# A change to a kernel

A Trainium2 kernel in raw Bass. Each change is traced through the code before it is run; then its result is given, and at the end why.

## The inputs

From the reference program:

~~~python
kernel_name = 'mk_gnn_resnorm_d4_gnn_r32_f7b516'
~~~

The reference program's inputs, by name, type and shape:

~~~text
x: float32 [50000, 128]
src: int32 [50000]
dst: int32 [50000]
edge_attr_3: float32 [50000, 3]
edge_attr_64: float32 [50000, 64]
edge_weight: float32 [50000]
L0_gnn_pool_w: float32 [128, 128]
L0_gnn_pool_b: float32 [128]
L0_gnn_lin_w: float32 [128, 128]
L0_gnn_lin_b: float32 [128]
L0_gnn_bias: float32 [128]
L1_gnn_Ws: float32 [4, 128, 128]
L1_gnn_bs: float32 [4, 128]
L1_gnn_gammas: float32 [4, 128]
L1_gnn_betas: float32 [4, 128]
L1_gnn_lin1_w: float32 [128, 128]
L1_gnn_lin1_b: float32 [128]
L2_gnn_W_up0: float32 [32, 32]
L2_gnn_W_up1: float32 [32, 32]
L2_gnn_mlp_w0: float32 [8, 64]
L2_gnn_mlp_b0: float32 [64]
L2_gnn_mlp_w1: float32 [64, 64]
L2_gnn_mlp_b1: float32 [64]
L2_gnn_mlp_w2: float32 [64, 128]
L2_gnn_mlp_b2: float32 [128]
L2_gnn_W_out0: float32 [64, 32]
L2_gnn_W_out1: float32 [64, 32]
L3_gnn_W1: float32 [64, 128]
L3_gnn_b1: float32 [128]
L3_gnn_W2: float32 [128, 128]
L3_gnn_b2: float32 [128]
~~~

## The kernel

This version passes the check below. Parts that the changes do not touch are left out, as marked.

~~~python
from contextlib import ExitStack
import concourse.bass as bass
from concourse import mybir
P = 128
D = 128
N = 50000
TILES = 392
NP = TILES * P
TPC = 4
CW = TPC * P
C = TILES // TPC
ROWS = NP + 2 * P
EXT = D + 2
LANES = 2
# ... lines 15 to 20 left out
I32 = mybir.dt.int32
# ... lines 22 to 27 left out
        self.sem = ctx.enter_context(nc.semaphore(name))
        self.base = 0
    def at(self, count):
        return count + self.base
RING = 4
class Chunk:
    def __init__(self, turn, lap):
        self.turn, self.lap = turn, lap
        self.k = RING * turn + lap
        self.slot = lap % 2
        self.round = RING // 2 * turn + lap // 2
# ... lines 39 to 44 stand in the diff
def paced(eng, step):
    for lap in range(RING):
        step(Chunk(0, lap))
    with eng.Fori(1, TURNS) as i:
        for lap in range(RING):
            step(Chunk(i, lap))
    for c in TAIL:
        step(c)
def skewed(eng, early, late):
    early(Chunk(0, 0))
    for lap in range(1, RING):
        early(Chunk(0, lap))
        late(Chunk(0, lap - 1))
    with eng.Fori(1, TURNS) as i:
        for lap in range(RING):
# ... lines 60 to 65 left out
def early_chunk(k, ring=2):
    return isinstance(k, int) and k < ring
def rows_of(table, k, width=D):
    return table[bass.ds(k * CW, CW), 0:width].rearrange("(t p) d -> p t d", p=P)
def build(nc, a, out):
    with ExitStack() as ctx:
        def sb(name, shape, dt=F32):
            return ctx.enter_context(nc.sbuf_tensor(name, shape, dt))
# ... lines 74 to 99 left out
        pos_i = sb("pos_i", [P, TILES], I32)
# ... lines 101 to 105 left out
        ident = sb("ident", [P, P])
# ... lines 107 to 110 left out
        lane = sb("lane", [P, 1])
# ... lines 112 to 128 left out
        h2s = sb("h2s", [64, 2, CW])
# ... lines 130 to 132 left out
        gat = sb("gat", [P, RING, TPC, EXT])
        idx = sb("idx", [P, RING, TPC], I32)
        xin = sb("xin", [P, 2, CW])
        brd = sb("brd", [P, 2, CW])
        sca = sb("sca", [P, 2, CW])
        tmp = sb("tmp", [P, 2, CW])
        res = sb("res", [P, 2, TPC, EXT])
        dev = sb("dev", [P, 2, 2, CW])
        sml = sb("sml", [P, 2, 64])
        scn = sb("scn", [P, 2, CW])
        row1 = sb("row1", [1, 2, CW])
# ... lines 144 to 150 stand in the diff
        got = [signal(f"got{i}") for i in range(RING)]
        idx_ready = signal("idx_ready")
        ld = [signal(f"ld{i}") for i in range(2)]
        stored = [signal(f"stored{i}") for i in range(2)]
# ... lines 155 to 157 left out
        pe_t = signal("pe_t")
# ... lines 159 to 161 left out
        act_r = signal("act_r")
# ... lines 163 to 165 left out
        x_a = signal("x_a")
        x_b = signal("x_b")
        x_c = signal("x_c")
        x_d = signal("x_d")
        x_e = signal("x_e")
        x_f = signal("x_f")
        zeroed = signal("zeroed")
        act_e = signal("act_e")
        x_g = signal("x_g")
        x_h = signal("x_h")
        x_i = signal("x_i")
        x_j = signal("x_j")
        lanes = [signal(f"lane{i}") for i in range(LANES)]
        sort_load, sort_key, sort_got, sort_put, sort_tile, sort_step, sort_run, sort_sum, sort_move = (
            signal("sort_" + name) for name in ("load", "key", "got", "put", "tile", "step", "run", "sum", "move"))
        turn = {e: ctx.enter_context(nc.semaphore(f"turn_{e}")) for e in ("pool", "dve", "act", "pe", "sp")}
# ... lines 182 to 188 left out
        def hold(eng, name):
            eng.sem_inc(turn[name], 1)
        def first(k):
            return isinstance(k, int) and k == 0
        def pool_ready(pool, c, index, freed, per=1):
            if not early_chunk(c.k, RING):
                pool.wait_ge(freed.sem, freed.at(per * (c.k - RING + 1)))
                hold(pool, "pool")
            pool.tensor_copy(idx[:, c.lap, :], index[:, bass.ds(c.k * TPC, TPC)]).then_inc(idx_ready.sem, 1)
# ... lines 198 to 211 left out
        def wait_got(eng, c):
            eng.wait_ge(got[c.lap].sem, got[c.lap].at(16 * TPC * c.turn + 16 * TPC))
        def wait_loads(eng, slot, n, each):
            eng.wait_ge(ld[slot].sem, ld[slot].at(16 * each * n + 16 * each))
        def tiles(ap):
            return ap.rearrange("p (t d) -> p t d", t=TPC)
        with nc.Block() as block:
            @block.gpsimd
            def _(pool):
# ... lines 221 to 224 left out
                for m, op, step, mult in ((ident, ALU.not_equal, -1, 1), (below, ALU.is_ge, 1, -1),
                                          (above, ALU.is_ge, -1, 1)):
                    pool.affine_select(out=m[:], in_=m[:], compare_op=op, fill=1.0, base=0,
                                       pattern=[[step, P]], channel_multiplier=mult).then_inc(pool_link.sem, 1)
                pool.tensor_copy(lane[:], idx[:, 0, 0:1]).then_inc(pool_link.sem, 1)
# ... lines 230 to 297 left out
        with nc.Block() as block:
            @block.gpsimd
            def _(pool):
                pool.wait_ge(dve_link.sem, f_base)
                flag = pool.value_load(unsorted, min_val=0, max_val=1)
                with pool.If(flag > 0):
# ... lines 304 to 306 left out
                    with pool.Fori(0, TILES) as t:
                        pool.dma_start(keys, a["dst_row"][bass.ds(t * P + 1, P)].partition_broadcast(P))\
                            .then_inc(sort_load.sem, 16)
                        pool.tensor_copy(key_of, dst_i[:, bass.ds(t, 1)]).then_inc(sort_key.sem, 1)
# ... lines 311 to 504 left out
        pe_t.base = 3
# ... lines 506 to 557 left out
        hot = lrg[:, 0:4096].bitcast(BF16).rearrange("p (s t q v) -> p s t q v", s=2, t=TPC, q=4)
        iota_i = lrg[:, 4096:4352].bitcast(I32)
        iota_b = lrg[:, 4352:4480].bitcast(BF16)
        key_i = lrg[:, 4480:4480 + 4 * TILES].bitcast(I32).rearrange("p (q t) -> p q t", q=4)
        key_f = lrg[:, 6048:6048 + 4 * TILES].rearrange("p (q t) -> p q t", q=4)
# ... lines 563 to 565 left out
        with nc.Block() as block:
# ... lines 567 to 583 left out
            def _(pe):
                for b in (6, 7):
                    pe.matmul(ps[b][:], zer[0:1, 0:P], zer[0:1, :], start=True, stop=False, skip_group_check=True)
                def turn_rows(c):
# ... lines 588 to 594 left out
                    mm.then_inc(pe_t.sem, 1)
                def out_rows(c):
                    k, slot, n = c.k, c.slot, c.round
                    pe.wait_ge(dve_s.sem, dve_s.at(k + 1))
                    if not early_chunk(k):
                        pe.wait_ge(act_r.sem, act_r.at(k - 1))
# ... lines 601 to 607 left out
                def late(c):
# ... lines 609 to 615 left out
                    pe.wait_ge(x_i.sem, x_i.at(16 * k + 16))
# ... lines 617 to 624 left out
                    mm.then_inc(x_g.sem, 1)
# ... lines 626 to 634 left out
                pe.wait_ge(act_r.sem, act_r.at(C))
# ... lines 636 to 640 left out
            def _(act):
                def evacuate(c):
                    k, slot, n = c.k, c.slot, c.round
                    act.wait_ge(pe_t.sem, pe_t.at(k + 1))
# ... lines 645 to 647 left out
                    act.activation(xin[:, slot, :], ps[slot][:], ACT.Copy).then_inc(act_x.sem, 1)
# ... lines 649 to 656 left out
                def finish(c):
# ... lines 658 to 662 left out
                    act.activation(res[:, slot, :, 0:D], tiles(ps[4 + slot][:]), ACT.Copy).then_inc(act_r.sem, 1)
                    act.wait_ge(act_r.sem, act_r.at(k + 1))
                    hold(act, "act")
                    act.dma_start(rows_of(t_agg, k), res[:, slot, :, 0:D]).then_inc(stored[slot].sem, 16)
# ... lines 667 to 680 left out
                for s in range(2):
                    act.wait_ge(stored[s].sem, stored[s].at(8 * C))
            @block.vector
            def _(dve):
# ... lines 685 to 689 left out
                                                          ALU.arith_shift_right))
                link(dve, dve_link, dve.tensor_copy(key_f[:], key_i[:]))
                dve.wait_ge(pool_link.sem, i_base + 1)
# ... lines 693 to 698 stand in the diff
                        dve.wait_ge(dve_s.sem, dve_s.at(k))
                    hold(dve, "dve")
                    dve.tensor_tensor(tmp[:, 0, :], sca[:, slot, :], brd[:, slot, :], ALU.mult).then_inc(x_b.sem, 1)
                    dve.wait_ge(x_b.sem, x_b.at(k + 1))
                    dve.wait_ge(x_c.sem, x_c.at(k + 1))
                    if not early_chunk(k):
                        dve.wait_ge(pe_o.sem, pe_o.at(k - 1))
                    hold(dve, "dve")
# ... lines 707 to 719 stand in the diff
                link(dve, dve_link, dve.tensor_scalar(cs, ps[6][:], 1.0, None, ALU.max))
                link(dve, dve_link, dve.tensor_copy(cd, ps[7][:]))
                link(dve, dve_link, dve.memset(t5, 1.0))
                for h in range(2):
                    link(dve, dve_link, dve.tensor_tensor_scan(
                        ep[:, h * 256:(h + 1) * 256], t5[:, 0:256], cd[:, h * 256:(h + 1) * 256], 0.0,
                        ALU.mult, ALU.add))
                link(dve, x_h, dve.tensor_copy(sml[:, 0, 0:2], ep[:, 255:512:256]))
                dve.wait_ge(pe_s.sem, h_base + 1)
                link(dve, dve_link, dve.tensor_copy(sml[:, 0, 2:4], ps[3][:, 0:2]))
                for h in range(2):
                    link(dve, dve_link, dve.tensor_scalar(ep[:, h * 256:(h + 1) * 256], ep[:, h * 256:(h + 1) * 256],
                                                          sml[:, 0, 2 + h:3 + h], -float(NP), ALU.add, ALU.add))
# ... lines 733 to 752 left out
        chunkwise(x_i, per=16)
        chunkwise(pe_t, pe_o, x_a, x_b, x_c, act_x, act_q, act_r, dve_s)
        chunkwise(*ld, *stored, per=8)
        def node_pass(base_rows, agg, stores, extend=False, lanes_in=None):
# ... lines 757 to 760 left out
            with nc.Block() as block:
# ... lines 762 to 766 left out
                def _(sp):
                    def load(c):
# ... lines 769 to 772 left out
                        if lanes_in:
                            for l, table in enumerate(lanes_in):
                                sp.dma_start(tiles(wide[:, slot, l, :]), rows_of(table, k)).then_inc(ld[slot].sem, 16)
                        else:
                            sp.dma_start(tiles(brd[:, slot, :]), rows_of(base_rows, k)).then_inc(ld[slot].sem, 16)
                    paced(sp, load)
                @block.vector
                def _(dve):
                    def stats(c):
# ... lines 782 to 785 left out
                        if not early_chunk(k):
                            dve.wait_ge(act_r.sem, act_r.at(k - 1))
# ... lines 788 to 791 left out
                        else:
                            dve.tensor_tensor(tiles(sca[:, slot, :]), gat[:, c.lap, :, 0:D], tiles(brd[:, slot, :]),
                                              ALU.add).then_inc(x_a.sem, 1)
# ... lines 795 to 804 left out
                    def scales(c):
# ... lines 806 to 808 left out
                        dve.reciprocal(sml[:, slot, 36:40], sml[:, slot, 32:36]).then_inc(x_f.sem, 1)
# ... lines 810 to 816 left out
                def _(act):
# ... lines 818 to 823 left out
                    def normalise(c):
# ... lines 825 to 832 left out
                        for t in range(TPC):
                            op = act.activation(res[:, slot, t, 0:D], sca[:, slot, t * P:(t + 1) * P], ACT.Identity,
                                                bias=sml[:, slot, 40 + t:41 + t], scale=sml[:, slot, 36 + t:37 + t])
                        op.then_inc(act_r.sem, 1)
                        act.wait_ge(act_r.sem, act_r.at(k + 1))
# ... lines 838 to 842 left out
                    for s in range(2):
                        act.wait_ge(stored[s].sem, stored[s].at(8 * C * len(stores)))
# ... lines 845 to 851 left out
        def gcn_pass(l):
            table = t_x1e if l == 0 else t_h[l - 1]
            radial = l == 1
            loads = 1 if l == 0 else 3 if radial else 2
            acc = lrg[:, 0:2 * CW]
            saves = 2 if l == 0 or radial else 1
            freed = x_a if l == 0 else pe_t
            p_base = pe_o.base
            with nc.Block() as block:
# ... lines 861 to 867 left out
                def _(sp):
                    def load(c):
# ... lines 870 to 876 left out
                        sp.dma_start(sq9[:, slot, :], r_sq[:, bass.ds(k * CW, CW)]).then_inc(ld[slot].sem, 16)
                        if radial:
                            sp.dma_start(embs[:, slot, :], r_emb[:, bass.ds(k * CW, CW)]).then_inc(ld[slot].sem, 16)
                        if l:
                            sp.dma_start(brd[:, slot, :], r_ns.rearrange("t p -> (t p)")[bass.ds(k * CW, CW)]
                                         .partition_broadcast(P)).then_inc(ld[slot].sem, 16)
                    paced(sp, load)
                @block.tensor
                def _(pe):
                    def turn_rows(c):
# ... lines 887 to 896 stand in the diff
                        else:
                            wait_got(pe, c)
                        if not early_chunk(k):
                            pe.wait_ge(act_x.sem, act_x.at(k - 1))
                            if l == 0:
# ... lines 902 to 908 stand in the diff
                            mm = pe.transpose(ps[slot][:, t * P:(t + 1) * P], rows_in, ident[:])
                        mm.then_inc(pe_t.sem, 1)
                    def late(c):
# ... lines 912 to 921 stand in the diff
                        if not early_chunk(k):
                            pe.wait_ge(act_r.sem, act_r.at(k - 1))
                        hold(pe, "pe")
                        for t in range(TPC):
                            pe.matmul(ps[4 + slot][:, t * P:(t + 1) * P], scn[:, slot, t * P:(t + 1) * P],
                                      gcn_w[:, l, :], start=True, stop=False)
                            mm = pe.matmul(ps[4 + slot][:, t * P:(t + 1) * P], sq9[:, slot, t * P:(t + 1) * P],
                                           bias9[:, l, :], start=False, stop=True)
# ... lines 930 to 935 stand in the diff
                                           ones[:, 0:1], start=(t == 0), stop=(t == TPC - 1))
                    mm.then_inc(x_f.sem, 1)
                @block.scalar
                def _(act):
                    def evacuate(c):
                        k, slot, n = c.k, c.slot, c.round
                        if radial:
                            act.wait_ge(x_d.sem, x_d.at(k + 1))
# ... lines 944 to 950 stand in the diff
                            act.wait_ge((dve_s if l == 0 else x_b).sem, (dve_s if l == 0 else x_b).at(k - 1))
                            if l == 0:
# ... lines 953 to 959 stand in the diff
                            act.dma_start(r_ns[bass.ds(k * TPC, TPC), :], nst[:, slot, :]).then_inc(stored[slot].sem, 16)
                            act.activation(xin[:, slot, :], ps[slot][:], ACT.Copy).then_inc(act_x.sem, 1)
                        else:
                            act.activation(xin[:, slot, :], ps[slot][:], ACT.Relu, bias=aff[:, l - 1, 1:2],
                                           scale=aff[:, l - 1, 0:1]).then_inc(act_x.sem, 1)
                    def square(c):
                        k, slot, n = c.k, c.slot, c.round
                        act.wait_ge(x_g.sem, x_g.at(k + 1))
                        if not early_chunk(k):
                            act.wait_ge(pe_s.sem, pe_s.at(k - 1))
                        hold(act, "act")
# ... lines 971 to 976 stand in the diff
                        if not early_chunk(k):
                            act.wait_ge(stored[slot].sem, stored[slot].at(16 * saves * n))
                            act.wait_ge(dve_d.sem, dve_d.at(k - 1))
                        hold(act, "act")
                        for t in range(TPC):
                            op = act.activation(res[:, slot, t, 0:D], ps[4 + slot][:, t * P:(t + 1) * P], ACT.Relu,
                                                scale=ndst[:, bass.ds(k * TPC + t, 1)])
                        op.then_inc(act_r.sem, 1)
                        act.wait_ge(act_r.sem, act_r.at(k + 1))
# ... lines 986 to 995 stand in the diff
                    if l < LANES:
                        act.dma_start(t_acc[l][NP:ROWS, :].rearrange("(p r) d -> p (r d)", p=P), zer[:, 0:2 * D])\
                           .then_inc(loaded.sem, 16)
                    skewed(act, evacuate, late)
                    square(LAST)
                    if l < LANES:
                        act.wait_ge(loaded.sem, loaded.at(16))
                    for s in range(2):
                        act.wait_ge(stored[s].sem, stored[s].at(8 * saves * C))
                    act.wait_ge(x_e.sem, x_e.at(1))
                    act.activation(sml[:, 1, 4:5], sml[:, 1, 3:4], ACT.Sqrt, bias=epsc[:, 0:1])\
# ... lines 1007 to 1025 stand in the diff
                        if not early_chunk(k):
                            dve.wait_ge(pe_o.sem, pe_o.at(k - 1))
                        if not first(k):
                            dve.wait_ge(dve_s.sem, dve_s.at(k))
                        hold(dve, "dve")
                        if l:
                            dve.tensor_tensor(tmp[:, slot, :], xin[:, slot, :], brd[:, slot, :], ALU.mult)\
# ... lines 1033 to 1035 left out
                        dve.tensor_tensor_scan(scn[:, slot, :], mask[:, bass.ds(k * CW, CW)],
                                               (tmp if l else xin)[:, slot, :],
                                               0.0 if first(k) else scn[:, 1 - slot, CW - 1:CW],
                                               ALU.mult, ALU.add).then_inc(dve_s.sem, 1)
                    def deviate(c):
                        k, slot, n = c.k, c.slot, c.round
                        dve.wait_ge(act_r.sem, act_r.at(k + 1))
# ... lines 1043 to 1050 left out
                        dve.tensor_tensor(tiles(dev[:, slot, 0, :]), tiles(dev[:, slot, 0, :]),
                                          ends[:, bass.ds(k * TPC, TPC)].unsqueeze(2).to_broadcast([P, TPC, D]),
                                          ALU.mult).then_inc(x_g.sem, 1)
                        if not first(k):
                            gather_sums(c.before)
                    def gather_sums(c):
                        k, slot = c.k, c.slot
                        dve.wait_ge(act_q.sem, act_q.at(k + 1))
                        if first(k):
                            dve.wait_ge(x_h.sem, x_h.at(1))
                        else:
                            dve.wait_ge(pe_s.sem, pe_s.at(k))
                        hold(dve, "dve")
# ... lines 1064 to 1069 stand in the diff
                    m = sml[:, 1, :]
                    link(dve, dve_link, dve.tensor_scalar(m[:, 0:2], ps[6][:, 0:2], 1.0 / N, None, ALU.mult))
                    link(dve, dve_link, dve.tensor_tensor(m[:, 2:3], m[:, 0:1], m[:, 0:1], ALU.mult))
# ... lines 1073 to 1075 left out
                    link(dve, dve_link, dve.tensor_tensor(aff[:, l, 0:1], m[:, 5:6], w["gamT"][:, l:l + 1], ALU.mult))
                    link(dve, dve_link, dve.tensor_scalar(m[:, 6:7], w["bsT"][:, l:l + 1], 0.0, m[:, 0:1],
                                                          ALU.max, ALU.add))
                    link(dve, dve_link, dve.tensor_tensor(m[:, 7:8], m[:, 6:7], aff[:, l, 0:1], ALU.mult))
# ... lines 1080 to 1101 left out
        with nc.Block() as block:
            @block.sync
            def _(sp):
                def load(c):
                    k, slot, n = c.k, c.slot, c.round
                    if not early_chunk(k):
                        sp.wait_ge(pe_t.sem, pe_t.at(L1 * (k - 1)))
# ... lines 1109 to 1113 left out
            def _(pe):
                def turn_rows(c):
                    k, slot, n = c.k, c.slot, c.round
                    wait_loads(pe, slot, n, L1)
                    for l in range(L1):
# ... lines 1119 to 1123 left out
                        mm.then_inc(pe_t.sem, 1)
                def late(c):
                    k, slot, n = c.k, c.slot, c.round
                    pe.wait_ge(dve_s.sem, dve_s.at(k + 1))
                    if not early_chunk(k):
                        pe.wait_ge(act_r.sem, act_r.at(k - 1))
# ... lines 1130 to 1138 left out
            def _(act):
                def normed(c):
                    k, slot, n = c.k, c.slot, c.round
                    for l in range(L1):
                        act.wait_ge(pe_t.sem, pe_t.at(L1 * k + l + 1))
                        if l == 0 and not early_chunk(k):
                            act.wait_ge(x_a.sem, x_a.at(2 * (k - 1)))
                        hold(act, "act")
                        act.activation(hfm[:, slot, l, :], ps[l][:], ACT.Relu, bias=aff[:, l, 1:2],
                                       scale=aff[:, l, 0:1]).then_inc(act_x.sem, 1)
                def finish(c):
# ... lines 1150 to 1154 left out
                    act.activation(res[:, slot, :, 0:D], tiles(ps[4 + slot][:]), ACT.Relu).then_inc(act_r.sem, 1)
                    act.wait_ge(act_r.sem, act_r.at(k + 1))
                    hold(act, "act")
                    act.dma_start(rows_of(t_agg, k), res[:, slot, :, 0:D]).then_inc(stored[slot].sem, 16)
                skewed(act, normed, finish)
                for s in range(2):
                    act.wait_ge(stored[s].sem, stored[s].at(8 * C))
# ... lines 1162 to 1182 left out
        chunkwise(x_a, per=2)
# ... lines 1184 to 1191 left out
        with nc.Block() as block:
# ... lines 1193 to 1196 left out
            def _(sp):
                def load(c):
# ... lines 1199 to 1204 left out
                    sp.dma_start(h2s[:, slot, :], r_h2[:, bass.ds(k * CW, CW)]).then_inc(ld[slot].sem, 16)
                    for c in range(4):
                        sp.dma_start(brd[32 * c:32 * c + 32, slot, :],
                                     r_y[c, bass.ds(k * CW, CW)].partition_broadcast(32)).then_inc(ld[slot].sem, 16)
                paced(sp, load)
            @block.tensor
            def _(pe):
                def early(c):
# ... lines 1213 to 1219 left out
                    mm.then_inc(pe_t.sem, 1)
                def out_rows(c):
                    k, slot, n = c.k, c.slot, c.round
                    pe.wait_ge(dve_s.sem, dve_s.at(2 * k + 2))
                    if not first(k):
                        pe.wait_ge(act_r.sem, act_r.at(k))
# ... lines 1226 to 1232 left out
                def late(c):
                    k, slot, n = c.k, c.slot, c.round
                    pe.wait_ge(act_x.sem, act_x.at(k + 1))
                    if not first(k):
                        pe.wait_ge(x_d.sem, x_d.at(k))
# ... lines 1238 to 1245 left out
                    pe.matmul(ps[4][:], w["mlp_w2A"][:], h2s[:, slot, :], start=True, stop=True).then_inc(pe_s.sem, 1)
                    pe.matmul(ps[6][:], w["w_ss"][:], xin[:, slot, :], start=True, stop=True).then_inc(x_a.sem, 1)
                    pe.matmul(ps[5][:], w["mlp_w2B"][:], h2s[:, slot, :], start=True, stop=True).then_inc(pe_s.sem, 1)
                    pe.wait_ge(x_b.sem, x_b.at(k + 1))
                    hold(pe, "pe")
                    pe.matmul(ps[7][:], w["w_dot"][:], vy, start=False, stop=True,
                              skip_group_check=True).then_inc(zeroed.sem, 1)
# ... lines 1253 to 1257 left out
            def _(act):
                def early(c):
                    k, slot, n = c.k, c.slot, c.round
                    act.wait_ge(pe_t.sem, pe_t.at(k + 1))
# ... lines 1262 to 1264 left out
                    act.activation(xin[:, slot, :], ps[slot][:], ACT.Copy).then_inc(act_x.sem, 1)
                def finish(c):
# ... lines 1267 to 1271 left out
                    act.activation(res[:, slot, :, 0:D], tiles(ps[3][:]), ACT.Copy,
                                   scale=1.0 / (32.0 ** 0.5 * 8.0 * 16.0)).then_inc(act_r.sem, 1)
                    act.wait_ge(act_r.sem, act_r.at(k + 1))
                    hold(act, "act")
                    act.dma_start(rows_of(t_agg, k), res[:, slot, :, 0:D]).then_inc(stored[slot].sem, 16)
                def late(c):
# ... lines 1278 to 1282 left out
                    act.activation(wA, ps[4][:], ACT.Identity, bias=w["mlp_b2A"][:, 0:1]).then_inc(dve_d.sem, 1)
                    act.wait_ge(pe_s.sem, pe_s.at(2 * k + 2))
                    if not first(k):
                        act.wait_ge(x_d.sem, x_d.at(k))
                    hold(act, "act")
                    act.activation(wB, ps[5][:], ACT.Identity, bias=w["mlp_b2B"][:, 0:1]).then_inc(dve_d.sem, 1)
# ... lines 1289 to 1292 left out
                for s in range(2):
                    act.wait_ge(stored[s].sem, stored[s].at(8 * C))
            @block.vector
            def _(dve):
                def step(c):
# ... lines 1298 to 1300 left out
                    if not first(k):
                        dve.wait_ge(zeroed.sem, zeroed.at(k))
                    hold(dve, "dve")
                    dve.tensor_tensor(vy, ps[7][:], brd[:, slot, :], ALU.mult).then_inc(x_b.sem, 1)
# ... lines 1305 to 1309 left out
                    dve.tensor_tensor(mA, ps[6][:], wA, ALU.mult).then_inc(act_e.sem, 1)
                    dve.wait_ge(act_e.sem, act_e.at(k + 1))
                    hold(dve, "dve")
                    dve.tensor_tensor(mA, mA, brd[:, slot, :], ALU.mult).then_inc(x_c.sem, 1)
# ... lines 1314 to 1318 left out
                    dve.tensor_tensor_scan(sA[slot], here, mA, 0.0 if first(k) else sA[1 - slot][:, CW - 1:CW],
                                           ALU.mult, ALU.add).then_inc(dve_s.sem, 1)
                    dve.wait_ge(zeroed.sem, zeroed.at(k + 1))
                    dve.wait_ge(dve_d.sem, dve_d.at(2 * k + 2))
                    hold(dve, "dve")
                    dve.tensor_tensor(mB, ps[7][:], wB, ALU.mult).then_inc(x_d.sem, 1)
                    dve.wait_ge(x_d.sem, x_d.at(k + 1))
                    hold(dve, "dve")
                    dve.tensor_tensor_scan(sB[slot], here, mB, 0.0 if first(k) else sB[1 - slot][:, CW - 1:CW],
                                           ALU.mult, ALU.add).then_inc(dve_s.sem, 1)
                paced(dve, step)
        gathered()
        chunkwise(pe_t, pe_o, x_b, x_c, x_d, act_x, act_r, act_e, zeroed)
        chunkwise(x_a, pe_s, dve_d, dve_s, per=2)
# ... lines 1333 to 1347 stand in the diff
            @block.gpsimd
            def _(pool):
                def scatter(c):
                    k, slot = c.k, c.slot
                    pool.wait_ge(act_r.sem, act_r.at(k + 1))
                    pool.wait_ge(x_d.sem, x_d.at(k + 1))
# ... lines 1354 to 1356 left out
                def scatter_tile(c, t):
                    lane, lap = t % LANES, t // LANES
                    if not (first(c.k) and lap == 0):
# ... lines 1360 to 1367 stand in the diff
                    pool_ready(pool, c, dst_i, x_b)
                    pool.wait_ge(act_r.sem, act_r.at(b.k + 1))
                    pool.wait_ge(x_d.sem, x_d.at(b.k + 1))
# ... lines 1371 to 1374 left out
                for lap in range(2):
                    pool_gather(pool, Chunk(0, lap), t_x3, dst_i, D, x_b)
                for lap in range(2, RING):
                    ahead(Chunk(0, lap))
                with pool.Fori(1, TURNS) as i:
                    for lap in range(RING):
                        ahead(Chunk(i, lap))
# ... lines 1382 to 1385 left out
                for lane in range(LANES):
                    pool.wait_ge(lanes[lane].sem, lanes[lane].at(16 * TPC // LANES * C))
            @block.sync
            def _(sp):
                def load(c):
                    k, slot, n = c.k, c.slot, c.round
                    if not early_chunk(k):
                        sp.wait_ge(pe_t.sem, pe_t.at(k - 1))
# ... lines 1394 to 1396 left out
                    sp.dma_start(att[:, slot, :], a["edge_attr"][:, bass.ds(k * CW, CW)]).then_inc(ld[slot].sem, 16)
# ... lines 1398 to 1401 left out
            def _(pe):
                def filt1(c):
# ... lines 1404 to 1408 left out
                    pe.matmul(ps[slot][:], w["W1"][:], att[:, slot, :], start=True, stop=True).then_inc(pe_t.sem, 1)
                def dedupe(c):
# ... lines 1411 to 1413 left out
                    if not early_chunk(k):
                        pe.wait_ge(act_r.sem, act_r.at(k - 1))
# ... lines 1416 to 1420 left out
                def late(c):
                    k, slot, n = c.k, c.slot, c.round
                    pe.wait_ge(x_e.sem, x_e.at(k + 1))
                    if not early_chunk(k):
                        pe.wait_ge(x_i.sem, x_i.at(k - 1))
# ... lines 1426 to 1432 left out
                    if not first(k):
                        dedupe(c.before)
                skewed(pe, filt1, late)
                dedupe(LAST)
            @block.scalar
            def _(act):
                def soft1(c):
                    k, slot, n = c.k, c.slot, c.round
                    act.wait_ge(x_g.sem, x_g.at(k + 1))
# ... lines 1442 to 1444 left out
                    hold(act, "act")
                    act.activation(f1[slot], f1[slot], ACT.Ln, bias=half[:, 0:1], scale=0.5).then_inc(act_x.sem, 1)
# ... lines 1447 to 1457 stand in the diff
                        summed(c.before)
                    act.wait_ge(x_h.sem, x_h.at(k + 1))
# ... lines 1460 to 1463 left out
                    act.activation(f2[slot], f2[slot], ACT.Ln, bias=half[:, 0:1], scale=0.5).then_inc(x_f.sem, 1)
                act.preload_act_table_set("natural_log_exp_and_others")
                skewed(act, soft1, late)
                summed(LAST)
            @block.vector
            def _(dve):
                link(dve, dve_link, dve.tensor_copy(src_f, esrc_i[:]))
                link(dve, dve_link, dve.tensor_scalar(away, src_f, -1.0, lane[:, 0:1], ALU.mult, ALU.add))
                link(dve, dve_link, dve.tensor_scalar(sml[:, 0, 63:64], w["b1"][:], -LOG2, None, ALU.add))
                def early(c):
                    k, slot, n = c.k, c.slot, c.round
                    dve.wait_ge(pe_t.sem, pe_t.at(k + 1))
# ... lines 1476 to 1478 left out
                    dve.tensor_scalar(f1[slot], ps[slot][:], w["b1"][:, 0:1], 40.0, ALU.add, ALU.min)\
                       .then_inc(x_g.sem, 1)
# ... lines 1481 to 1483 left out
                    if not first(k):
                        dve.wait_ge(x_d.sem, x_d.at(k))
                    hold(dve, "dve")
                    dve.tensor_tensor(tiles(eqs[slot]), tiles(srow[slot]),
                                      esrc_i[:, bass.ds(k * TPC, TPC)].unsqueeze(2).to_broadcast([P, TPC, P]),
                                      ALU.is_equal).then_inc(x_a.sem, 1)
                    dve.wait_ge(x_a.sem, x_a.at(k + 1))
                    hold(dve, "dve")
                    dve.tensor_tensor(tiles(eqb), tiles(eqs[slot]), below[:].unsqueeze(1).to_broadcast([P, TPC, P]),
                                      ALU.mult).then_inc(x_c.sem, 1)
                    dve.wait_ge(x_c.sem, x_c.at(4 * k + 1))
                    hold(dve, "dve")
                    dve.tensor_reduce(sml[:, slot, 0:TPC], tiles(eqb), AX, ALU.max).then_inc(x_c.sem, 1)
                    dve.wait_ge(x_c.sem, x_c.at(4 * k + 2))
                    hold(dve, "dve")
                    dve.tensor_tensor(sml[:, slot, 8:8 + TPC], sml[:, slot, 0:TPC], away[:, bass.ds(k * TPC, TPC)],
                                      ALU.mult).then_inc(x_c.sem, 1)
                    dve.wait_ge(x_c.sem, x_c.at(4 * k + 3))
                    hold(dve, "dve")
# ... lines 1503 to 1513 stand in the diff
                                             op0=ALU.add, op1=ALU.max).then_inc(x_e.sem, 1)
                def late(c):
# ... lines 1516 to 1520 left out
                def message(c):
# ... lines 1522 to 1526 left out
                    dve.scalar_tensor_tensor(out=msg[slot], in0=ps[2 + slot][:], scalar=-LOG2, in1=f2[slot],
                                             op0=ALU.add, op1=ALU.max).then_inc(x_i.sem, 1)
                    dve.wait_ge(x_i.sem, x_i.at(k + 1))
# ... lines 1530 to 1605 left out
~~~

## The check

Each version is built for the chip and then run in the instruction-level simulator with its race detector on. The run must end, and the outputs must be finite and agree with the reference within bounds. A version can fail by a data race, a semaphore race, a deadlock, NaN or inf, wrong values, a read of memory that it has not written, or a refusal by the build. The simulator fills memory that was never written with NaN and refuses most reads of bytes that still belong to an earlier tile.

## Change 1, to the kernel above

~~~diff
--- before.py
+++ after.py
@@ -39,6 +39,9 @@
     @property
     def before(self):
         return Chunk(self.turn, self.lap - 1) if self.lap else Chunk(self.turn - 1, RING - 1)
+    @property
+    def after(self):
+        return Chunk(self.turn, self.lap + 1) if self.lap < RING - 1 else Chunk(self.turn + 1, 0)
 TURNS = C // RING
 TAIL = [Chunk(TURNS, lap) for lap in range(C % RING)]
 LAST = TAIL[-1]
@@ -144,7 +147,7 @@
         nst = sb("nst", [TPC, 2, P])
         embs = sb("embs", [8, 2, CW])
         att = sb("att", [64, 2, CW])
-        sidx = sb("sidx", [P, 2, TPC], I32)
+        sidx = sb("sidx", [P, RING, TPC], I32)
         lrg = sb("lrg", [P, 5 * 2048])
         ps = [ctx.enter_context(nc.psum_tensor(f"ps{i}", [P, CW], F32)) for i in range(8)]
         loaded = signal("loaded")
@@ -693,6 +696,13 @@
                 link(dve, dve_link, dve.tensor_copy(iota_b, iota_i))
                 def scan(c):
                     k, slot, n = c.k, c.slot, c.round
+                    if not early_chunk(k):
+                        dve.wait_ge(x_g.sem, x_g.at(k - 1))
+                        hold(dve, "dve")
+                    for t in range(TPC):
+                        for q in range(4):
+                            dve.tensor_scalar(hot[:, slot, t, q, :], iota_b, key_f[:, q, bass.ds(k * TPC + t, 1)],
+                                              None, ALU.is_equal).then_inc(x_i.sem, 1)
                     wait_loads(dve, slot, n, 1)
                     dve.wait_ge(act_q.sem, act_q.at(k + 1))
                     if not first(k):
@@ -707,13 +717,6 @@
                     dve.tensor_tensor_scan(scn[:, slot, :], neg[slot], tmp[:, 0, :],
                                            0.0 if first(k) else scn[:, 1 - slot, CW - 1:CW],
                                            ALU.add, ALU.max).then_inc(dve_s.sem, 1)
-                    if not early_chunk(k):
-                        dve.wait_ge(x_g.sem, x_g.at(k - 1))
-                        hold(dve, "dve")
-                    for t in range(TPC):
-                        for q in range(4):
-                            dve.tensor_scalar(hot[:, slot, t, q, :], iota_b, key_f[:, q, bass.ds(k * TPC + t, 1)],
-                                              None, ALU.is_equal).then_inc(x_i.sem, 1)
                 paced(dve, scan)
                 dve.wait_ge(x_g.sem, x_g.at(C))
                 cs, cd, ep, z, t5 = (work[:, i, :] for i in range(5))
@@ -887,10 +890,10 @@
                         k, slot, n = c.k, c.slot, c.round
                         if radial:
                             wait_loads(pe, slot, n, loads)
-                            if not first(k):
-                                pe.wait_ge(x_i.sem, x_i.at(k))
+                            if not early_chunk(k):
+                                pe.wait_ge(x_i.sem, x_i.at(k - 1))
                             hold(pe, "pe")
-                            pe.matmul(ps[2][0:64, :], w["mlp_w0"][:], embs[:, slot, :], start=True, stop=True)\
+                            pe.matmul(ps[2 + slot][0:64, :], w["mlp_w0"][:], embs[:, slot, :], start=True, stop=True)\
                               .then_inc(x_d.sem, 1)
                         if l == 0:
                             pe.wait_ge(x_a.sem, x_a.at(3 * k + 3))
@@ -902,7 +905,7 @@
                                 pe.wait_ge(x_d.sem, x_d.at(k - 1))
                         hold(pe, "pe")
                         if l == 0:
-                            pe.matmul(ps[7][0:TPC, slot * P:(slot + 1) * P], sml[:, slot, 0:TPC], ident[:],
+                            pe.matmul(ps[2 + slot][0:TPC, 0:P], sml[:, slot, 0:TPC], ident[:],
                                       start=True, stop=True)
                         for t in range(TPC):
                             rows_in = sca[:, slot, t * P:(t + 1) * P] if l == 0 else gat[:, c.lap, t, 0:D]
@@ -912,10 +915,10 @@
                         k, slot, n = c.k, c.slot, c.round
                         if radial:
                             pe.wait_ge(x_i.sem, x_i.at(k + 1))
-                            if not first(k):
-                                pe.wait_ge(x_j.sem, x_j.at(k))
+                            if not early_chunk(k):
+                                pe.wait_ge(x_j.sem, x_j.at(k - 1))
                             hold(pe, "pe")
-                            pe.matmul(ps[3][0:64, :], w["mlp_w1"][:], sca[0:64, slot, :], start=True, stop=True)\
+                            pe.matmul(ps[6 + slot][0:64, :], w["mlp_w1"][:], sca[0:64, slot, :], start=True, stop=True)\
                               .then_inc(zeroed.sem, 1)
                         pe.wait_ge(dve_s.sem, dve_s.at(k + 1))
                         wait_loads(pe, slot, n, loads)
@@ -930,6 +933,8 @@
                         mm.then_inc(pe_o.sem, 1)
                     skewed(pe, turn_rows, late)
                     pe.wait_ge(pe_s.sem, pe_s.at(C))
+                    if radial:
+                        pe.wait_ge(x_j.sem, x_j.at(C))
                     for q in range(2):
                         for t in range(TPC):
                             mm = pe.matmul(ps[6][:, q:q + 1], acc[:, q * CW + t * P:q * CW + (t + 1) * P],
@@ -944,7 +949,7 @@
                             if not early_chunk(k):
                                 act.wait_ge(zeroed.sem, zeroed.at(k - 1))
                             hold(act, "act")
-                            act.activation(sca[0:64, slot, :], ps[2][0:64, :], ACT.Silu, bias=w["mlp_b0"][:, 0:1])\
+                            act.activation(sca[0:64, slot, :], ps[2 + slot][0:64, :], ACT.Silu, bias=w["mlp_b0"][:, 0:1])\
                                .then_inc(x_i.sem, 1)
                         act.wait_ge(pe_t.sem, pe_t.at(k + 1))
                         if not early_chunk(k):
@@ -953,7 +958,7 @@
                                 act.wait_ge(stored[slot].sem, stored[slot].at(16 * saves * n))
                         hold(act, "act")
                         if l == 0:
-                            act.activation(nst[:, slot, :], ps[7][0:TPC, slot * P:(slot + 1) * P], ACT.Copy)\
+                            act.activation(nst[:, slot, :], ps[2 + slot][0:TPC, 0:P], ACT.Copy)\
                                .then_inc(x_d.sem, 1)
                             act.wait_ge(x_d.sem, x_d.at(k + 1))
                             hold(act, "act")
@@ -971,6 +976,13 @@
                         act.activation(dev[:, slot, 1, :], dev[:, slot, 0, :], ACT.Square).then_inc(act_q.sem, 1)
                     def late(c):
                         k, slot, n = c.k, c.slot, c.round
+                        if radial:
+                            act.wait_ge(zeroed.sem, zeroed.at(k + 1))
+                            if not early_chunk(k):
+                                act.wait_ge(stored[slot].sem, stored[slot].at(16 * saves * n))
+                            hold(act, "act")
+                            act.activation(h2s[:, slot, :], ps[6 + slot][0:64, :], ACT.Silu, bias=w["mlp_b1"][:, 0:1])\
+                               .then_inc(x_j.sem, 1)
                         if not first(k):
                             square(c.before)
                         act.wait_ge(pe_o.sem, pe_o.at(k + 1))
@@ -986,10 +998,6 @@
                         hold(act, "act")
                         act.dma_start(rows_of(t_h[l], k), res[:, slot, :, 0:D]).then_inc(stored[slot].sem, 16)
                         if radial:
-                            act.wait_ge(zeroed.sem, zeroed.at(k + 1))
-                            hold(act, "act")
-                            act.activation(h2s[:, slot, :], ps[3][0:64, :], ACT.Silu, bias=w["mlp_b1"][:, 0:1])\
-                               .then_inc(x_j.sem, 1)
                             act.wait_ge(x_j.sem, x_j.at(k + 1))
                             hold(act, "act")
                             act.dma_start(r_h2[:, bass.ds(k * CW, CW)], h2s[:, slot, :]).then_inc(stored[slot].sem, 16)
@@ -1007,19 +1015,22 @@
                        .then_inc(act_link.sem, 1)
                 @block.vector
                 def _(dve):
+                    def normed(c):
+                        k, slot, n = c.k, c.slot, c.round
+                        wait_got(dve, c)
+                        if not early_chunk(k):
+                            dve.wait_ge(pe_t.sem, pe_t.at(k - 1))
+                        hold(dve, "dve")
+                        dve.tensor_copy(sml[:, slot, 0:TPC], gat[:, c.lap, :, D]).then_inc(x_a.sem, 1)
+                        dve.tensor_tensor(tiles(sca[:, slot, :]), gat[:, c.lap, :, 0:D],
+                                          gat[:, c.lap, :, D:D + 1].to_broadcast([P, TPC, D]), ALU.mult)\
+                           .then_inc(x_a.sem, 1)
+                        dve.tensor_copy(pos_i[:, bass.ds(k * TPC, TPC)], gat[:, c.lap, :, D + 1])\
+                           .then_inc(x_a.sem, 1)
                     def scan(c):
                         k, slot, n = c.k, c.slot, c.round
-                        if l == 0:
-                            wait_got(dve, c)
-                            if not early_chunk(k):
-                                dve.wait_ge(pe_t.sem, pe_t.at(k - 1))
-                            hold(dve, "dve")
-                            dve.tensor_copy(sml[:, slot, 0:TPC], gat[:, c.lap, :, D]).then_inc(x_a.sem, 1)
-                            dve.tensor_tensor(tiles(sca[:, slot, :]), gat[:, c.lap, :, 0:D],
-                                              gat[:, c.lap, :, D:D + 1].to_broadcast([P, TPC, D]), ALU.mult)\
-                               .then_inc(x_a.sem, 1)
-                            dve.tensor_copy(pos_i[:, bass.ds(k * TPC, TPC)], gat[:, c.lap, :, D + 1])\
-                               .then_inc(x_a.sem, 1)
+                        if l == 0 and c is not LAST:
+                            normed(c.after)
                         dve.wait_ge(act_x.sem, act_x.at(k + 1))
                         if l:
                             wait_loads(dve, slot, n, loads)
@@ -1064,6 +1075,8 @@
                         dve.tensor_tensor(acc, acc, dev[:, slot, :, :].rearrange("p q v -> p (q v)"), ALU.add)\
                            .then_inc(pe_s.sem, 1)
                     dve.memset(acc, 0.0).then_inc(x_h.sem, 1)
+                    if l == 0:
+                        normed(Chunk(0, 0))
                     skewed(dve, scan, deviate)
                     gather_sums(LAST)
                     dve.wait_ge(x_f.sem, x_f.at(1))
@@ -1333,15 +1346,13 @@
         chunkwise(*ld, per=8 * 5)
         chunkwise(*stored, per=8)
         node_pass(t_x2, t_agg, [t_x3, t_acc[0], t_acc[1]])
-        eq = lrg[:, 0:512].rearrange("p (t v) -> p t v", t=TPC)
         eqs = [lrg[:, 1024 * s:1024 * s + CW] for s in range(2)]
         eqb = lrg[:, 512:1024]
         f1 = [lrg[:, 2048 + CW * s:2048 + CW * (s + 1)] for s in range(2)]
         f2 = [lrg[:, 3072 + CW * s:3072 + CW * (s + 1)] for s in range(2)]
         msg = [lrg[:, 4096 + CW * s:4096 + CW * (s + 1)] for s in range(2)]
         srow = [lrg[:, 5120 + CW * s:5120 + CW * (s + 1)].bitcast(I32) for s in range(2)]
-        ab = lrg[:, 6144:6144 + CW]
-        ex = lrg[:, 6656:6656 + CW]
+        summed_rows = dev[:].rearrange("p a b (t d) -> p (a b) t d", d=D)
         src_f = lrg[:, 8192:8192 + TILES]
         away = lrg[:, 8704:8704 + TILES]
         with nc.Block() as block:
@@ -1360,8 +1371,8 @@
                         pool.wait_ge(lanes[lane].sem, lanes[lane].at(16 * (TPC // LANES * c.k + lap)))
                         hold(pool, "pool")
                     pool.indirect_dma_start(t_acc[lane],
-                                            bass.IndirectOffsetOnAxis(ap=sidx[:, c.slot, t:t + 1], axis=0),
-                                            res[:, c.slot, t, 0:D], None, compute_op=ALU.add)\
+                                            bass.IndirectOffsetOnAxis(ap=sidx[:, c.lap, t:t + 1], axis=0),
+                                            summed_rows[:, c.lap, t, :], None, compute_op=ALU.add)\
                         .then_inc(lanes[lane].sem, 16)
                 def ahead(c):
                     b = c.before.before
@@ -1447,11 +1458,11 @@
                 def summed(c):
                     k, slot, n = c.k, c.slot, c.round
                     act.wait_ge(pe_o.sem, pe_o.at(k + 1))
-                    if not early_chunk(k):
+                    if not early_chunk(k, RING):
                         for lane in range(LANES):
-                            act.wait_ge(lanes[lane].sem, lanes[lane].at(16 * TPC // LANES * (k - 1)))
+                            act.wait_ge(lanes[lane].sem, lanes[lane].at(16 * TPC // LANES * (k - RING + 2)))
                     hold(act, "act")
-                    act.activation(res[:, slot, :, 0:D], tiles(ps[4 + slot][:]), ACT.Copy).then_inc(act_r.sem, 1)
+                    act.activation(summed_rows[:, c.lap, :, :], tiles(ps[4 + slot][:]), ACT.Copy).then_inc(act_r.sem, 1)
                 def late(c):
                     k, slot, n = c.k, c.slot, c.round
                     if not first(k):
@@ -1503,11 +1514,11 @@
                     dve.tensor_tensor(sml[:, slot, 16:16 + TPC], sml[:, slot, 8:8 + TPC],
                                       src_f[:, bass.ds(k * TPC, TPC)], ALU.add).then_inc(x_c.sem, 1)
                     dve.wait_ge(x_c.sem, x_c.at(4 * k + 4))
-                    if not early_chunk(k):
+                    if not early_chunk(k, RING):
                         for lane in range(LANES):
-                            dve.wait_ge(lanes[lane].sem, lanes[lane].at(16 * TPC // LANES * (k - 1)))
-                    hold(dve, "dve")
-                    dve.tensor_copy(sidx[:, slot, :], sml[:, slot, 16:16 + TPC]).then_inc(x_d.sem, 1)
+                            dve.wait_ge(lanes[lane].sem, lanes[lane].at(16 * TPC // LANES * (k - RING + 1)))
+                    hold(dve, "dve")
+                    dve.tensor_copy(sidx[:, c.lap, :], sml[:, slot, 16:16 + TPC]).then_inc(x_d.sem, 1)
                     dve.wait_ge(act_x.sem, act_x.at(k + 1))
                     hold(dve, "dve")
                     dve.scalar_tensor_tensor(out=f1[slot], in0=ps[slot][:], scalar=sml[:, 0, 63:64], in1=f1[slot],
~~~

### Trace

1. Hunks in order.
 - `Chunk.after` is added.
 - `sidx` grows from 2 to `RING` slots (32 more bytes per partition).
 - First scan block: the `hot` compares and the `x_g` wait move to the top of `scan`.
 - `gcn_pass` PE, radial: w0 goes to `ps[2 + slot]` and w1 to `ps[6 + slot]`, with waits on `x_i`, `x_j` loosened to k-1. For l == 0 the small matmul moves from `ps[7]` to `ps[2 + slot]`. A closing `x_j` wait is added.
 - `gcn_pass` ACT: reads follow the new banks. The `h2s` Silu moves to the top of `late`, with a `stored` wait.
 - `gcn_pass` DVE: `normed` is split out and run one chunk ahead.
 - Last block: `eq`, `ab`, `ex` are removed and `summed_rows` is a view of `dev`. Scatter, `summed` and `sidx` use `c.lap`, with new `lanes` counts.

2. `after`: Chunk(0,3).after is Chunk(1,0), k = 4. Chunk(i,3).after is Chunk(i+1,0); at i = 23 that is k = 96, the first tail chunk. C = 392/4 = 98, TURNS = 24, TAIL = 96, 97. TAIL[0].after gives k = 97. `c is not LAST` stops chunk 97, provided the tail loop passes the TAIL objects, as the printed `for c in TAIL` of `paced` does; the tail of `skewed` is left out. The expression `self.turn + 1` on a loop value mirrors the existing `self.turn - 1`. The largest column start, 97*4 = 388, fits 392.

3. `hot` moved up. Does the first trip read `iota_b` or `key_f` unfinished? Both are written through `link(dve, dve_link, ...)`, and the same helper already carries direct DVE read-after-write chains, such as `key_i` to `key_f`. Its body is left out. Overwriting `hot[:, slot]` at chunk k needs PE's use of k-2, which `x_g.at(k - 1)` gives.

4. Can the earlier wait close a cycle? scan(k) now waits for x_g = k-1 before it raises `dve_s` to k+1. PE's counting for k-2 needs `x_i.at(16*(k-2)+16)`, raised in scan(k-2). Even if PE runs `out_rows(k-1)` first, that wants dve_s = k, given by scan(k-1). Nothing printed on that path wants scan(k). `x_i` still gets 16 per chunk, matching `chunkwise(x_i, per=16)`. After the loop, the last DVE instruction is now the scan rather than the compare; `x_g.at(C)` still precedes the reads of `ps[6]` and `ps[7]`. What `work` aliases is left out.

5. l == 0, `ps[2 + slot]`: PE writes [0:4, 0:128] after `x_d.at(k - 1)`, meaning that the nst copy of k-2 has finished. ACT reads the same slice after `pe_t.at(k + 1)`, which sits on the last transpose. The Trainium skill states that matmuls complete in program order, so the small matmul is in by then. The two slots are now in separate banks, so PE on k+1 does not meet ACT's read of k.

6. `normed(k+1)` inside scan(k). It overwrites `sca[:, slot]` and `sml[:, slot, 0:4]`, last read by PE's chunk k-1. Its wait is `pe_t.at((k+1)-1)` = k, which is chunk k-1 transposed. For k+1 = 0 and 1 no older reader exists in the block. Arrival is covered by `wait_got(dve, c)` with the new chunk's lap and turn. PE's `x_a.at(3 * k + 3)` is met by three increments per chunk, in order on one engine; 98 chunks give 294 in both versions.

7. Deadlock there? scan(k) waits for got(k+1) and pe_t = k. Gather k+1 waits for x_a = 3(k-2), that is normed(k-3), long issued. turn_rows(k-1) needs normed(k-1), issued in scan(k-2), and act_x = k-2, which is evacuate(k-3), wanting dve_s = k-4. PE reaches turn_rows(k-1) after late(k-3), wanting dve_s = k-2 and act_r = k-4. All of it comes before scan(k). For k = 0: normed(0), normed(1), then act_x = 1, which follows from normed(0) alone.

8. Radial w0: PE writes `ps[2 + slot]` once x_i = k-1, so Silu of k-2 has read that bank. ACT waits `x_d.at(k + 1)`. `sca[0:64, slot]` is still held by `zeroed.at(k - 1)`. w1 writes `ps[6 + slot]` once x_j = k-1, so the `h2s` Silu of k-2 has read that bank. Partitions 0:64 start at 0 and the width of 512 fp32 is one bank.

9. End of the radial pass: PE writes `ps[6][:, q:q+1]`. Chunk 96's Silu read `ps[6]`; `x_j.at(C)` orders all 98 reads first.

10. Moved `h2s` Silu. Does it overwrite a row still being stored? `stored[slot].at(16 * saves * n)` with saves = 2 waits for both stores of each of the n earlier rounds, including the r_h2 store of k-2. The new store still waits `x_j.at(k + 1)`. Is there a cycle because `zeroed` is now awaited before `square(c.before)`? ACT late(k) waits for PE's w1 of k, which needs x_i = k+1 (evacuate(k), earlier on ACT) and x_j = k-1 (late(k-2)). PE must first pass turn_rows(k+1), needing act_x = k and x_i = k, and late(k-1), needing dve_s = k and act_r = k-2. None of these needs square(k-1). The release lines of `load` are left out; the buffers that it fills (`sq9`, `embs`, `brd`) are read by PE and scan, not by square.

11. `summed_rows`: `dev` is [P, 2, 2, 512], so the view is [P, 4, 4, 128], four dense laps. ACT writes [P, 4, 128] per lap, the shape of `tiles(ps[...])`; the DMA reads 128 contiguous fp32 elements. `dev` has no other printed use in this block, and earlier users sit in earlier blocks.

12. `summed(k)` overwrites lap k % 4, read by scatter k-4. Its wait is 32*(k-2), which is scatters through k-3, one more than required. At k = 4: 64, chunks 0 and 1. Can that hang? Scatter k-3 is issued in `ahead(k-1)`, which needs act_r = k-2 and x_d = k-2, from summed(k-3) and early(k-3), both before. It also waits x_b = k-4, from an older message. No cycle appears.

13. `sidx[:, c.lap, :]` at k waits 32*(k-3), scatters through k-4, exactly the last reader of that lap. Each `scatter_tile` waits for the previous DMA on its lane, so at most one DMA per lane is counting, and no partial counts can mix. Scatter indexes with `b.lap`, the same chunk in both buffers.

14. Did the old tighter `lanes` wait shelter other buffers? It implied pe_o = k-1 for `msg` and `eqs`. The write of `eqs[slot]` comes before that wait in `early`, so its protection against dedupe(k-2) must come from somewhere earlier; the lines just before it are left out, as are those of `message`. `ps[4 + slot]` keeps its printed `act_r.at(k - 1)`.

15. Removed names: `eq`, `ab`, `ex` occur in no printed line. Lines left out cannot be judged.

16. Weighing: every loosened wait is matched by a doubled or quadrupled buffer, and no added wait points forward. The riskiest new access is ACT's write to `summed_rows[:, c.lap]` beside DMA reads, closed by the `lanes` wait at `k - RING + 2`. The remaining doubt is a transitive order through hidden lines in the last block. The forecast is a pass.

Verdict before the run: it passes the check (chance of passing: 82 in 100).

### Result

The version passed the check.

## Why change 1 passed

A near version failed with a data race:

~~~text
PsumBankConflict: PSUM bank conflict (core 0): PE WRITE(ps7) and the earlier Activation READ(ps7) both use PSUM bank 7, partitions 0-31, and nothing orders them: the earlier instruction is Activation instruction #1281 and engine PE is only synchronized with Activation instructions through #1279.
Prior Instruction I-3916 : ACT Activation out=[dt.float32@nst_set:[[256, 4], [1, 128]]] in=[dt.float32@ps7_set:[[512, 4], [1, 128]], 0, 1, 0] func=ActivationFunctionType.Copy  update:S[x_d]++1
[cut]
~~~

From that version to this one:

~~~diff
--- before.py
+++ after.py
@@ -906,5 +906,5 @@
                         hold(pe, "pe")
                         if l == 0:
-                            pe.matmul(ps[7][0:TPC, slot * P:(slot + 1) * P], sml[:, slot, 0:TPC], ident[:],
+                            pe.matmul(ps[2 + slot][0:TPC, 0:P], sml[:, slot, 0:TPC], ident[:],
                                       start=True, stop=True)
                         for t in range(TPC):
@@ -959,5 +959,5 @@
                         hold(act, "act")
                         if l == 0:
-                            act.activation(nst[:, slot, :], ps[7][0:TPC, slot * P:(slot + 1) * P], ACT.Copy)\
+                            act.activation(nst[:, slot, :], ps[2 + slot][0:TPC, 0:P], ACT.Copy)\
                                .then_inc(x_d.sem, 1)
                             act.wait_ge(x_d.sem, x_d.at(k + 1))
~~~

The change was most likely to break at the small matmul for `l == 0`. Before it, `scan` of chunk k-1 passed `dve.wait_ge(act_x.sem, act_x.at(k + 1))`, which there means act_x = k, before the DVE started the products of chunk k. ACT raises that count after its nst copy. So PE, waiting for `x_a.at(3 * k + 3)`, came after ACT's read of chunk k-1, even though both slots shared bank 7.

With `normed(c.after)` placed ahead of that wait, the order is gone. PE's own `x_d.at(k - 1)` covers only the copy of chunk k-2. The near version kept `ps[7][0:TPC, slot * P:(slot + 1) * P]`: different columns, but one bank and the same partitions. Its message names this: PE writes ps7 after an Activation Copy that updates x_d, with PE synchronized through #1279 and the read being #1281.

The only lines that differ put both accesses on `ps[2 + slot]`. Adjacent chunks then use different banks, and a bank's reuse after two chunks is covered by `x_d.at(k - 1)`. The deciding rule, that two engines must be ordered per bank and partition group whatever the columns, is in the message and in the Trainium skill's PSUM page.

The trace in hindsight. The forecast was right. Step 5 decided it: `x_d.at(k - 1)` covers chunk k-2, and separate banks keep PE on k+1 away from ACT's read of k. It did not say that the look-ahead in step 6 removed the order which had protected bank 7.

One false detail, in step 16: "a doubled or quadrupled buffer". No buffer quadrupled: `sidx` and the summed rows go from two slots to four, and the w0, w1 and nst outputs from one bank to two.

Step 3 rested on the unprinted body of `link`, step 7 on unprinted gather arguments, and step 14 on unprinted lines before the `eqs` write. The pass settles those doubts for the simulator only; the chip was not run.

To carry over. When a producer is moved ahead of a wait, list the orders that the wait gave indirectly to other engines. Check them per PSUM bank and partition group, since disjoint column slices of one bank do not keep two engines apart.
